# A change to a kernel

A Trainium2 kernel in raw Bass. Each change is traced through the code before it is run; then its result is given, and at the end why.

## The inputs

From the reference program:

~~~python
kernel_name = 'mk_adaln_ffn_d2_seqx_r4_87d449'
~~~

The reference program's inputs, by name, type and shape:

~~~text
x: float32 [64, 64, 1024]
cond_128: float32 [64, 128]
fside_S_0: float32 [64]
L0_cond_weight: float32 [64, 16, 9]
L0_cond_c_weight: float32 [64, 128]
L0_ffn_weight: float32 [1024, 1024]
L1_cond_W0: float32 [128, 128]
L1_cond_b0: float32 [128]
L1_cond_W1: float32 [128, 128]
L1_cond_b1: float32 [128]
L1_cond_W2: float32 [128, 8]
L1_cond_b2: float32 [8]
L1_cond_weight: float32 [8, 64, 64, 1]
L1_cond_bias_k: float32 [8, 64]
L1_ffn_W: float32 [1024, 1024]
L1_ffn_b: float32 [1024]
L1_ffn_A: float32 [1024, 32]
L1_ffn_Bmat: float32 [32, 1024]
L1_ffn_LiMEs: float32 [8, 32]
~~~

## The kernel

This version passes the check below. Parts that the changes do not touch are left out, as marked.

~~~python
from contextlib import ExitStack
import numpy as np
import concourse.bass as bass
from concourse import mybir
F32 = mybir.dt.float32
F16 = mybir.dt.float16
BF16 = mybir.dt.bfloat16
U32 = mybir.dt.uint32
I32 = mybir.dt.int32
ALU = mybir.AluOpType
ACT = mybir.ActivationFunctionType
AX = mybir.AxisListType
P = 128
B, CH, L = 64, 64, 1024
GRP, CG = 4, 16
TAPS = 9
PH = 8
MB = L // PH
MW = MB + 1
NT = B // 2
NL = L // P
HALF = L // 2
NK, HID = 8, 128
R, E = 32, 8
ZR = R + E
NTOK = B * CH
NANCH = NTOK // 2
NJ = NANCH // P
ZW = 64 + ZR
QMAX = 127.0
MAGIC = 12582912.0
EXPMASK = 0x7F800000
TOP = 13
RING = 6
KEPT = NT - RING
ORDER = tuple(range(KEPT, NT)) + tuple(range(KEPT))
NXB = 10
W_ABS, W_BOUND, W_SPLIT = 3, 11, 13
PACK = {}
PACK_W = 0
# ... lines 41 to 45 left out
def program(nc, x, x_phases, conv_taps, pack, w_nat, w_rows, w_q, mix_w, w_b, b_ffn, out):
    ctx = ExitStack()
    with ctx:
        ctx.enter_context(nc.allow_non_contiguous_dma(reason="small weights"))
        def sb(name, shape, dt):
            return ctx.enter_context(nc.sbuf_tensor(name, shape, dt))
        sems = {}
        def sem(name):
            if name not in sems:
                sems[name] = ctx.enter_context(nc.semaphore(name))
            return sems[name]
        def wait(eng, name, val):
            if val > 0:
                eng.wait_ge(sem(name), val)
# ... lines 60 to 84 left out
        b_rank = row_bias[0:R, :]
        ident = sb("ident", [P, P], F32)
        identb = sb("identb", [P, P], BF16)
        ones16 = sb("ones16", [P, 1], F16)
# ... lines 89 to 116 left out
        w_sum = sb("w_sum", [P, NL], F32)
        w_max = sb("w_max", [P, 1], F32)
        w_top = sb("w_top", [1, 1], F32)
        w_exp = sb("w_exp", [P, 1], F32)
        w_up = sb("w_up", [P, 1], F32)
# ... lines 122 to 150 left out
        ps = ctx.enter_context(nc.psum_tensor("ps", [P, 8 * 512], F32))
        def bank(n, k=1):
            return ps[:, n * 512:(n + k) * 512]
        ps_conv, ps_mix, ps_tr, ps_small, ps_dense = bank(0, 2), bank(2, 2), bank(4), bank(5), bank(6, 2)
        ps_trb = ps_tr.bitcast(BF16)
        ps_g = bank(2, 4)
        agg_dram = nc.dram_tensor("agg_scratch", [2, B, CH, 32], F32, kind="Internal").ap()
        aggb_dram = nc.dram_tensor("aggb_scratch", [B * CH], F32, kind="Internal").ap()
        x1_dram = nc.dram_tensor("x1_scratch", [NT, P, L], F32, kind="Internal").ap()
        x2_dram = nc.dram_tensor("x2_scratch", [KEPT, P, L], F32, kind="Internal").ap()
        def acc_bank(t, h):
            return bank(h) if t else bank(2 + h)
        def dense_bank(n, h):
            return bank(6 + h) if n % 2 == 0 else bank(h)
        def delta_bank(n, h):
            return bank(2 + 2 * (n % 2) + h)
        def x2_slot(n):
            return (KEPT + n) % RING
        def xb(n):
            s = n % NXB
            if s < 3:
                return x_ph[:, s, 0:L]
            return x_in[:, s - 3, :] if s < 6 else mix_late[:, s - 6, :]
# ... lines 174 to 177 left out
        def _(sp):
            def load_wq(o):
                sp.dma_start(wq_nat[:, o * L:(o + 1) * L], w_q[o * P:(o + 1) * P, :]).then_inc(sem(f"wq_loaded{o}"), 16)
            def load_phases(t):
                wait(sp, "conv_ready", t - 2)
                sp.dma_start(x_ph[:, t % 3, :], x_phases[t]).then_inc(sem(f"ph_loaded{t % 3}"), 16)
            def load_x(t):
                wait(sp, "x1_ready", 2 * (t - 2))
                sp.dma_start(x_in[:, t % 3, :], x_t[t]).then_inc(sem(f"x_loaded{t % 3}"), 16)
# ... lines 187 to 217 left out
            sp.wait_ge(sem("agg_b_saved"), 16)
            sp.dma_start(zT[64:ZW, :], aggb_dram.rearrange("(a n) -> a n", a=1).to_broadcast([ZR, NTOK])).then_inc(sem("z_bias_loaded"), 16)
            sp.dma_start(mixb_col[:, :], aggb_dram.rearrange("(t p) -> p t", p=P)).then_inc(sem("mixb_col_loaded"), 16)
            def save_x1(t):
                wait(sp, "x1_ready", 2 * t + 2)
                sp.dma_start(x1_dram[t], x1[:, t % 2, :]).then_inc(sem(f"x1_saved{t % 2}"), 16)
            def save_x2(t):
                wait(sp, "lo_ready", 2 * t + 2)
                sp.dma_start(x2_dram[t], ring[:, t % RING, :]).then_inc(sem(f"x2_moved{t % RING}"), 16)
            def load_w(j):
                if 2 <= j < NL + 2:
                    sp.wait_ge(sem("w_abs_ready"), j - 1)
                    sp.wait_ge(sem("w_sum_ready"), j - 1)
                elif j >= NL + 2:
                    sp.wait_ge(sem("w_lo_ready"), j - 1 - NL)
                k = j % NL
                sp.dma_start(wst[:, j % 2, :], (w_nat if j < NL else w_rows)[k * P:(k + 1) * P, :]).then_inc(sem(f"w_loaded{j % 2}"), 16)
# ... lines 235 to 246 left out
            def fetch_x2(n):
                t = ORDER[n]
                sp.wait_ge(sem("dense_ready"), 2 * (n - RING) + 2)
                sp.wait_ge(sem(f"x2_moved{t % RING}"), 16 * (t // RING + 1))
                sp.dma_start(ring[:, x2_slot(n), :], x2_dram[t]).then_inc(sem(f"x2_moved{x2_slot(n)}"), 16)
            load_phases(3)
            load_x(2)
            for c in range(1, NT + 2):
# ... lines 255 to 266 left out
                if c == 2:
                    sp.dma_start(bias_b[:, :], b_ffn.rearrange("(a l) -> a l", a=1).to_broadcast([P, L])).then_inc(sem("bias_loaded"), 16)
                if c == NT:
                    for n in range(3):
# ... lines 271 to 278 left out
        def _(pe):
            mm, tr = nc.tensor.matmul, nc.tensor.transpose
            def wq_transposed(o, h):
                pe.wait_ge(sem("wq_rounded"), o + 1)
                if o >= 1:
                    pe.wait_ge(sem("wqT_ready"), 2 * o - 1 + h)
                q = wq_nat[:, o * L:(o + 1) * L].rearrange("p (m e) -> p e m", e=PH)
                for p in range(4):
                    last = tr(bank(6 + h)[:, p * P:(p + 1) * P], q[:, 4 * h + p, :], ident[:, :])
                last.then_inc(sem("wqT_psum"), 1)
            def wq_scales_out(h):
                pe.wait_ge(sem("wq_rounded"), 4 * h + 4)
                pe.wait_ge(sem("agg_ready"), 4)
                if h == 0:
                    pe.wait_ge(sem("agg_b_ready"), 1)
                for o in range(4 * h, 4 * h + 4):
                    last = mm(ps_mix[:, o * P:(o + 1) * P], wq_scale[:, o:o + 1].to_broadcast([P, P]), ident[:, :], start=True, stop=True)
                last.then_inc(sem("wsc_psum"), 1)
            def agg_weights(j):
                if j >= 2:
                    pe.wait_ge(sem("agg_ready"), j - 1)
                else:
                    pe.wait_ge(sem("attT_ready"), 1)
                    pe.wait_ge(sem("kw_loaded"), 16)
                for h in range(2):
                    o = 32 * h + 8 * j
                    last = mm(bank(3 + j % 2)[h * B:(h + 1) * B, :], attT[:, :], kw[:, o * CH:(o + 8) * CH], start=True, stop=True)
                last.then_inc(sem("agg_psum"), 1)
            def conv(t):
# ... lines 308 to 310 left out
                for g in range(GRP):
                    if g % 2 == 0 and t > 2:
                        wait(pe, "f_ready", 2 * t - 3 + g // 2)
                    o = ps_conv[:, g * 2 * MB:(g + 1) * 2 * MB]
                    mm(o, conv_w[:, g, P:2 * P], xp[:, g, :, 0:MB], start=True, stop=False)
                    last = mm(o, conv_w[:, g, 0:P], xp[:, g, :, 1:MW], start=False, stop=True)
                last.then_inc(sem("conv_ready"), 1)
            def z_done(c):
                return max(2 * ((c - 2) // 2), 0)
            def row_total(t):
                wait(pe, "x1sum_ready", t + 1)
                wait(pe, "yinv_ready", min(t + 2, NT))
                top = x1sum[:, t % 2:t % 2 + 1].bitcast(BF16)[:, 1:2]
                mm(ps_small[:, 140:141], ones_b[:, :], top, start=True, stop=True).then_inc(sem("total_psum"), 1)
            def tokens_out(t):
                wait(pe, "yq_ready", t + 1)
                wait(pe, "yqT_ready", t)
                wait(pe, "z_ready", z_done(t + 1))
                if t == 0:
                    pe.wait_ge(sem("agg_ready"), 4)
                for s in range(8):
                    last = tr(ps_trb[:, s * P:(s + 1) * P], yq[:, s, :], identb[:, :])
                last.then_inc(sem("yqT_psum"), 1)
            def mix(t, h):
                if t == 0 and h == 0:
                    pe.wait_ge(sem("mixT_loaded"), 64)
                wait(pe, "x1_ready", 2 * t + 2)
                wait(pe, "lo_ready", 2 * t - 1 + h)
                for k in range(4):
                    ck = 4 * h + k
                    last = mm(ps_mix[:, ck * P:(ck + 1) * P], x1[:, t % 2, ck * P:(ck + 1) * P], mixT[:, t, :], start=True, stop=True)
                last.then_inc(sem("mix_ready"), 1)
            def int_product(t, h, lo=0, hi=PH):
                if lo == 0:
                    wait(pe, "yqT_ready", t + 1)
                    wait(pe, "f_ready", 2 * t - 1 + h)
                    if t == 0:
                        pe.wait_ge(sem("wqT_ready"), 8 * h + 8)
                        pe.wait_ge(sem("wsc_ready"), h + 1)
                    else:
                        wait(pe, "yb_ready", min(t + 2, NT))
                for p in range(lo, hi):
                    last = mm(acc_bank(t, h), yqT[:, p, :], wqT[:, p, h * HALF:(h + 1) * HALF], start=p == 0, stop=p == PH - 1)
                if hi == PH:
                    last.then_inc(sem("acc_ready"), 1)
            def max_rows(t):
                wait(pe, "rowmax_ready", t + 1)
                wait(pe, "bound_ready", 2 * (t - 2) + 1)
                tr(ps_small[0:8, 0:P], rowmax[:, :], ident[:, :]).then_inc(sem("rowmaxT_ready"), 1)
            def max_back(t):
                wait(pe, "chanmax_ready", t + 1)
                tr(ps_small[:, 128:136], chanmax_rep[:, :, :].rearrange("p a c -> p (a c)"), ident[0:8, 0:8]).then_inc(sem("max_psum"), 1)
            def z_bias_sums():
                pe.wait_ge(sem("z_w_ready"), 1)
                for n, c in ((0, 0), (1, 64)):
                    for k in range(NL):
                        last = mm(bank(6)[64:ZW, 0:1], z_w[:, k, c:c + ZR], ones16[:, 0:1],
                                  start=n == 0 and k == 0, stop=n == 1 and k == NL - 1)
                last.then_inc(sem("z_col_psum"), 1)
            def rank_pair(t):
                wait(pe, "lo_ready", 2 * t + 4)
                wait(pe, "z_ready", t)
                wait(pe, "yqT_ready", min(t + 3, NT))
                if t == 0:
                    pe.wait_ge(sem("z_w_ready"), 1)
                s = t % RING
                for k in range(NL):
                    mm(ps_tr[0:ZW, 0:2 * P], z_w[:, k, :], x2_cols[:, s:s + 2, 0, k, :], start=k == 0, stop=False, skip_group_check=True)
                for k in range(NL):
                    last = mm(ps_tr[0:ZR, 0:2 * P], z_w[:, k, 0:ZR], x2_cols[:, s:s + 2, 1, k, :],
                              start=False, stop=k == NL - 1, skip_group_check=True)
                last.then_inc(sem("z_psum"), 1)
            anchors = zT.rearrange("p (j a e) -> p j a e", a=P, e=2)
            def logits_out(j):
                wait(pe, "z_ready", 2 * j + 2)
                if j == 0:
                    pe.wait_ge(sem("gate_w_ready"), 1)
                    pe.wait_ge(sem("limesT_ready"), 1)
                o = 256 + j * 2 * E
                return mm(ps_small[:, o:o + 2 * E], anchors[0:ZR, j, :, 1], gate_w[:, :], start=True, stop=True)
            def dense(n, h, lo=0, hi=NL):
                if lo == 0:
                    if n == 0 and h == 0:
                        pe.wait_ge(sem("w_lo_ready"), NL)
                        pe.wait_ge(sem("wsum_ready"), 1)
                    if n == 1:
                        pe.wait_ge(sem("f_ready"), 2 * NT)
                    if n < RING:
                        pe.wait_ge(sem("lo_ready"), 2 * (KEPT + n) + 2)
                    else:
                        pe.wait_ge(sem(f"x2_moved{x2_slot(n)}"), 16 * (len(range(x2_slot(n), KEPT, RING)) + n // RING))
                    wait(pe, "folded", 2 * n - 3 + h)
                o = dense_bank(n, h)
                for k in range(lo, hi):
                    for i, (a, w) in enumerate(((0, 0), (0, 1), (1, 0))):
                        last = mm(o, x2_cols[:, x2_slot(n), a, k, :], ffn_wT[:, w, k, h * HALF:(h + 1) * HALF],
                                  start=k == 0 and i == 0, stop=k == NL - 1 and i == 2)
                if hi == NL:
                    last.then_inc(sem("dense_ready"), 1)
            def warm(n):
                for _ in range(n):
                    mm(bank(3)[:, 0:P], identb[:, :], identb[:, :], start=True, stop=True)
            pe.wait_ge(sem("ident_ready"), 2)
            warm(24)
            pe.wait_ge(sem("pack1_loaded"), 16)
            for g in range(GRP):
                last = mm(ps_small[:, 128 + g * B:128 + (g + 1) * B], pk[:, PACK["w_ctx"]][:, g * P:(g + 1) * P],
                          pk[:, PACK["condT"]], start=True, stop=True)
            last.then_inc(sem("ctx_psum"), 1)
            mm(bank(2)[:, 0:B], pk[:, PACK["mw0"]], pk[:, PACK["condT"]], start=True, stop=True).then_inc(sem("mlp_psum"), 1)
            pe.wait_ge(sem("h_act"), 1)
            mm(bank(2)[:, 64:64 + B], pk[:, PACK["mw1"]], h0[:, :], start=True, stop=True).then_inc(sem("mlp_psum"), 1)
            pe.wait_ge(sem("h_act"), 2)
            mm(bank(2)[0:B, 128:128 + NK], h1[:, :], pk[:, PACK["mw2"]], start=True, stop=True).then_inc(sem("mlp_psum"), 1)
            pe.wait_ge(sem("conv_w_loaded"), 16)
            conv(0)
            wq_transposed(0, 0)
            wq_transposed(0, 1)
            pe.wait_ge(sem("att_ready"), 1)
            tr(bank(2)[0:NK, 192:192 + B], att[:, :], ident[0:B, 0:B]).then_inc(sem("mlp_psum"), 1)
            wq_transposed(1, 0)
            wq_transposed(1, 1)
            warm(16)
            max_rows(0)
            conv(1)
            max_back(0)
            agg_weights(0)
            agg_weights(1)
            wq_transposed(2, 0)
            wq_transposed(2, 1)
            pe.wait_ge(sem("pack2_loaded"), 16)
            mm(bank(2)[0:B, 256:256 + CH], attT[:, :], pk[0:NK, PACK["mixb"]], start=True, stop=True).then_inc(sem("agg_b_psum"), 1)
            tr(bank(2)[0:R, 384:384 + E], pk[0:E, PACK["limes"]], ident[0:E, 0:E]).then_inc(sem("limesT_psum"), 1)
            agg_weights(2)
            agg_weights(3)
            wq_transposed(3, 0)
            wq_transposed(3, 1)
            wq_transposed(4, 0)
            wq_transposed(4, 1)
            max_rows(1)
            tokens_out(0)
            wq_scales_out(0)
            max_back(1)
            wq_transposed(5, 0)
            wq_transposed(5, 1)
            wq_transposed(6, 0)
            wq_transposed(6, 1)
            int_product(0, 0)
            wq_transposed(7, 0)
            wq_transposed(7, 1)
            wq_scales_out(1)
            conv(2)
            int_product(0, 1)
            pe.wait_ge(sem("s_max_ready"), 5)
            pe.wait_ge(sem("yinv_ready"), 2)
            tr(ps_small[0:5, 160:288], s_max[:, :], ident[:, :]).then_inc(sem("s_top_psum"), 1)
            logits_at = {c: [] for c in range(W_BOUND + 1, NT)}
            j = 0
            for c in logits_at:
                while 2 * j + 2 <= z_done(c - 1) and len(logits_at[c]) < 2:
                    logits_at[c].append(j)
                    j += 1
            for c in range(2, NT):
                if c > 2:
                    conv(c)
                if c == 2:
                    pe.wait_ge(sem("s_top_ready"), 1)
                    mm(ps_small[:, 300:305], s_top[:, 0:1].to_broadcast([5, P]), ident[0:5, 0:5], start=True, stop=True).then_inc(sem("s_top_psum"), 1)
                if c == 2:
                    tokens_out(c - 1)
                    pe.wait_ge(sem("s_scale_ready"), 1)
                if c > W_BOUND:
                    wait(pe, "yinv_ready", c)
                    for j in logits_at[c]:
                        logits_out(j)
                row_total(c - 2)
                if c == W_BOUND:
                    pe.wait_ge(sem("w_max_ready"), 1)
                    tr(ps_small[0:1, 160:288], w_max[:, :], ident[:, :]).then_inc(sem("w_top_psum"), 1)
                if c > 2:
                    tokens_out(c - 1)
                if c == W_BOUND:
                    pe.wait_ge(sem("bound_ready"), 2 * (c - 2) + 1)
                    pe.wait_ge(sem("w_top_ready"), 1)
                    mm(ps_small[:, 300:301], w_top[:, 0:1].to_broadcast([1, P]), ident[0:1, 0:1], start=True, stop=True).then_inc(sem("w_top_psum"), 1)
                mix(c - 2, 0)
                mix(c - 2, 1)
                int_product(c - 1, 0, 0, 3)
                max_rows(c)
                int_product(c - 1, 0, 3, 8)
                max_back(c)
                int_product(c - 1, 1)
                if c == 2:
                    z_bias_sums()
                if c % 2 == 1:
                    rank_pair(c - 3)
                if c == W_BOUND:
                    pe.wait_ge(sem("w_sum_ready"), NL)
                    for o in range(NL):
                        last = mm(ps_dense[:, o * P:(o + 1) * P], w_sum[:, o:o + 1].to_broadcast([P, P]), ident[:, :], start=True, stop=True)
                    last.then_inc(sem("wsum_psum"), 1)
            dense(0, 0, 0, 5)
            row_total(NT - 2)
            tokens_out(NT - 1)
            mix(NT - 2, 0)
            mix(NT - 2, 1)
            dense(0, 0, 5, 8)
            int_product(NT - 1, 0)
            int_product(NT - 1, 1)
            dense(0, 1, 0, 4)
            row_total(NT - 1)
            mix(NT - 1, 0)
            mix(NT - 1, 1)
            dense(0, 1, 4, 8)
            dense(1, 0, 0, 2)
            pe.wait_ge(sem("bound_ready"), 2 * NT - 1)
            logits_out(NJ - 2)
            rank_pair(NT - 2)
            dense(1, 0, 2, 5)
            logits_out(NJ - 1).then_inc(sem("logits_psum"), 1)
            dense(1, 0, 5, 8)
            pe.wait_ge(sem("gmax_ready"), 2)
            tr(ps_small[0:2, 0:P], gmx[:, 0:2], ident[:, :]).then_inc(sem("g_top_psum"), 1)
            dense(1, 1, 0, 2)
            pe.wait_ge(sem("g_top_ready"), 1)
            mm(ps_small[:, 128:130], g_top[:, 0:1].to_broadcast([2, P]), ident[0:2, 0:2], start=True, stop=True).then_inc(sem("g_top_psum"), 1)
            dense(1, 1, 2, 8)
            dense(2, 0)
            dense(2, 1)
            pe.wait_ge(sem("gate_ready"), 1)
            for j in range(NJ):
                last = tr(ps_g[0:E, j * P:(j + 1) * P], gate[:, 7, j, :], ident[:, :])
            last.then_inc(sem("gateT_psum"), 1)
            dense(3, 0, 0, 5)
            for k in (3, 0, 1, 2):
                pe.wait_ge(sem("gateT_ready"), 2)
                mm(ps_g[0:R, k * 512:(k + 1) * 512], limes_n[:, :], gateT[k // 2][:, (k % 2) * 512:(k % 2 + 1) * 512],
                   start=True, stop=True).then_inc(sem("pmix_psum"), 1)
            dense(3, 0, 5, 8)
            dense(3, 1)
            dense(4, 0, 0, 3)
            pe.wait_ge(sem("z_max_ready"), 4)
            tr(ps_small[0:NT, 0:R], z_max[:, :], ident[0:R, 0:R]).then_inc(sem("z_top_psum"), 1)
            dense(4, 0, 3, 5)
            pe.wait_ge(sem("z_top_ready"), 1)
            mm(ps_small[:, 128:128 + NT], z_top[:, 0:1].to_broadcast([NT, P]), ident[0:NT, 0:NT], start=True, stop=True).then_inc(sem("z_top_psum"), 1)
            dense(4, 0, 5, 8)
            def delta(n):
                t = ORDER[n]
                pe.wait_ge(sem("z_parts_ready"), (t // 8 + 1) % 4 + 1)
                if n < 2:
                    pe.wait_ge(sem("b_parts_ready"), 2)
                    pe.wait_ge(sem("z_exp_ready"), 1)
                wait(pe, "out_ready", 2 * (n - 1))
                for h in range(2):
                    last = mm(delta_bank(n, h), z_parts[:, t * P:(t + 1) * P], b_parts[:, h * HALF:(h + 1) * HALF], start=True, stop=True)
                last.then_inc(sem("delta_ready"), 1)
            dense(4, 1)
            delta(0)
            for n in range(5, 8):
                dense(n, 0)
                delta(2 * n - 9)
                dense(n, 1)
                if n < 7:
                    delta(2 * n - 8)
            for n in range(8, NT):
                if n < NT - 1:
                    dense(n, 0)
                    delta(n - 2)
                    dense(n, 1)
                else:
                    dense(n, 0)
                    delta(n - 2)
                    delta(n - 1)
                    dense(n, 1, 0, 2)
                    delta(n)
                    dense(n, 1, 2, 8)
        @block.scalar
        def _(act):
            A = nc.scalar.activation
            def wq_out(o):
                for h in range(2):
                    act.wait_ge(sem("wqT_psum"), 2 * o + h + 1)
                    A(wqT[:, 4 * h:4 * h + 4, o * P:(o + 1) * P], bank(6 + h).rearrange("p (e c) -> p e c", e=4),
                      ACT.Identity, bias=neg_magic[:, 0:1]).then_inc(sem("wqT_ready"), 1)
            def wsc_out(h):
                act.wait_ge(sem("wsc_psum"), h + 1)
                A(wsc_b[:, h * HALF:(h + 1) * HALF], bank(2 + h), ACT.Copy).then_inc(sem("wsc_ready"), 1)
            def agg_out(j):
                act.wait_ge(sem("agg_psum"), j + 1)
                A(agg[:, :, 8 * j:8 * j + 8].rearrange("b i o -> b o i"),
                  bank(3 + j % 2).rearrange("b (o i) -> b o i", o=8), ACT.Copy).then_inc(sem("agg_ready"), 1)
            def row_sums(t):
                wait(act, "x1_ready", 2 * t + 2)
                wait(act, "total_psum", t - 1)
                wait(act, "x1sum_ready", t)
                wait(act, "w_sum_ready", min(t + 2 - W_ABS, NL))
                A(abs_junk[:, :], x1[:, t % 2, :], ACT.Abs, accum_out=x1sum[:, t % 2:t % 2 + 1]).then_inc(sem("x1sum_ready"), 1)
            def tokens_sb(t):
                wait(act, "yqT_psum", t + 1)
                wait(act, "acc_ready", 2 * t)
                A(yqT[:, :, :].rearrange("m p (s c) -> m s p c", s=8),
                  ps_trb.rearrange("m (s p c) -> m s p c", s=8, p=PH), ACT.Copy).then_inc(sem("yqT_ready"), 1)
            def high(t, h):
                wait(act, "mix_ready", 2 * t + 1 + h)
                if h == 0:
                    wait(act, "t_ready", 2 * t + 2)
                    if t >= RING:
                        act.wait_ge(sem("z_psum"), (t - RING) // 2 + 1)
                        act.wait_ge(sem(f"x2_moved{t % RING}"), 16 * (t // RING))
                A(x2_cols[:, t % RING, 0, 4 * h:4 * h + 4, :].rearrange("p c t -> p (c t)"), bank(2 + h),
                  ACT.Copy, scale=t_up[:, t % 4:t % 4 + 1]).then_inc(sem("hi_ready"), 1)
            def scale_rows(t):
                wait(act, "yinv_ready", t + 1)
                wait(act, "yq_ready", t)
                for s in range(8):
                    last = A(yv[:, s, :], yb[:, s, :], ACT.Copy, scale=yinv[:, s:s + 1])
                last.then_inc(sem("yv_ready"), 1)
            def w_abs(k):
                act.wait_ge(sem(f"w_loaded{k % 2}"), 16 * (k // 2 + 1))
                act.wait_ge(sem("x1sum_ready"), k + W_ABS - 1)
                A(abs_junk[:, :], wst[:, k % 2, :], ACT.Abs, accum_out=w_part[:, k:k + 1]).then_inc(sem("w_abs_ready"), 1)
            def w_sums(k):
                act.wait_ge(sem("w_abs_ready"), k + 1)
                A(abs_junk[:, :], wst[:, k % 2, :], ACT.Copy, accum_out=w_sum[:, k:k + 1]).then_inc(sem("w_sum_ready"), 1)
            def w_high(k):
                act.wait_ge(sem("w_scale_ready"), 2)
                act.wait_ge(sem(f"w_loaded{k % 2}"), 16 * ((NL + k) // 2 + 1))
                A(ffn_wT[:, 0, k, :], wst[:, k % 2, :], ACT.Copy, scale=w_up[:, 0:1]).then_inc(sem("w_hi_ready"), 1)
            def token_bias(n):
                if n == 0:
                    act.wait_ge(sem("mixb_col_loaded"), 16)
                    act.wait_ge(sem("wsum_ready"), 1)
                wait(act, "xb_fixed", n)
                t = ORDER[n]
                A(row_bias[:, :], wsum_b[:, :], ACT.Copy, scale=mixb_col[:, t:t + 1]).then_inc(sem("row_bias_ready"), 1)
            def z_bias(k):
                if k == 0:
                    act.wait_ge(sem("z_bias_loaded"), 16)
                    act.wait_ge(sem("z_col_ready"), 1)
                cols = zT[64:ZW, k * 1024:(k + 1) * 1024]
                A(cols, cols, ACT.Copy, scale=z_col[64:ZW, :]).then_inc(sem("z_bias_ready"), 1)
# ... lines 653 to 684 left out
            for c in range(2, NT):
# ... lines 686 to 705 left out
                if 0 <= c - W_ABS < NL:
                    w_sums(c - W_ABS)
                if c == W_BOUND + 1:
                    act.wait_ge(sem("wsum_psum"), 1)
                    A(wsum_b[:, :], ps_dense, ACT.Copy).then_inc(sem("wsum_ready"), 1)
# ... lines 711 to 733 left out
            def z_high(i, k):
                act.wait_ge(sem("z_scaled"), i + 1)
                for n in range(2):
                    A(z_parts[n * R:(n + 1) * R, k * 1024:(k + 1) * 1024], zT[0:R, k * 1024:(k + 1) * 1024], ACT.Copy).then_inc(sem("z_high"), 1)
            def store(n):
                act.wait_ge(sem("out_ready"), 2 * n + 2)
                act.dma_start(out_t[ORDER[n]], xb(n)).then_inc(sem(f"xb_moved{n % NXB}"), 16)
# ... lines 741 to 764 left out
        def _(pool):
            g = nc.gpsimd
            g.memset(ident[:, :], 0.0).then_inc(sem("ident_zero"), 1)
            g.memset(identb[:, :], 0.0).then_inc(sem("ident_zero"), 1)
            pool.wait_ge(sem("ident_zero"), 2)
            for m in (ident, identb):
                g.affine_select(out=m[:, :], in_=m[:, :], compare_op=ALU.not_equal, fill=1.0, base=0,
                                pattern=[[-1, P]], channel_multiplier=1).then_inc(sem("ident_ready"), 1)
            g.memset(neg_magic[:, :], -MAGIC).then_inc(sem("magic_ready"), 1)
            def mixT_zero(e):
                g.memset(mixT[e * CH:(e + 1) * CH, :, (1 - e) * CH:(2 - e) * CH], 0.0).then_inc(sem("mixT_zeroed"), 1)
# ... lines 776 to 783 left out
            def add_layer0(t, h):
                wait(pool, "f_ready", 2 * t + h + 1)
                if h == 0:
                    wait(pool, f"x_loaded{t % 3}", 16 * (t // 3 + 1))
                    wait(pool, "mix_ready", 2 * t - 2)
                    wait(pool, "x1sum_ready", t - 1)
                    wait(pool, f"x1_saved{t % 2}", 16 * (t // 2))
                s = slice(h * HALF, (h + 1) * HALF)
                g.tensor_tensor(x1[:, t % 2, s], x_in[:, t % 3, s], f16[:, s], ALU.add).then_inc(sem("x1_ready"), 1)
            def w_low(k):
                pool.wait_ge(sem("w_hi_ready"), k + 1)
                src = wst[:, k % 2, :]
                g.tensor_scalar(src, src, w_up[:, 0:1], None, ALU.mult).then_inc(sem("w_scaled"), 1)
                pool.wait_ge(sem("w_scaled"), k + 1)
                g.tensor_tensor(ffn_wT[:, 1, k, :], src, ffn_wT[:, 0, k, :], ALU.subtract).then_inc(sem("w_lo_ready"), 1)
            def add_biases(n):
                if n == 0:
                    pool.wait_ge(sem("bias_loaded"), 16)
                pool.wait_ge(sem(f"xb_moved{n % NXB}"), 32 * (n // NXB) + 16)
                g.tensor_tensor(xb(n), xb(n), bias_b[:, :], ALU.add).then_inc(sem("xb_biased"), 1)
                pool.wait_ge(sem("xb_biased"), n + 1)
                pool.wait_ge(sem("row_bias_ready"), n + 1)
                g.tensor_tensor(xb(n), xb(n), row_bias[:, :], ALU.add).then_inc(sem("xb_fixed"), 1)
# ... lines 807 to 819 left out
        def _(dve):
            v = nc.vector
            chain = [0]
            def link(ins):
                chain[0] += 1
                ins.then_inc(sem("vector_chain"), 1)
                dve.wait_ge(sem("vector_chain"), chain[0])
            dve.wait_ge(sem("ident_ready"), 2)
            v.memset(gate_w[:, :], 0.0).then_inc(sem("gate_w_zeroed"), 1)
            dve.wait_ge(sem("gate_w_zeroed"), 1)
            v.tensor_copy(gate_w[R:ZR, 0:E], ident[R:ZR, R:ZR]).then_inc(sem("gate_w_ready"), 1)
            v.tensor_reduce(set_mask[:, :], ident[:, :].rearrange("p (s c) -> p s c", c=CG), AX.X, ALU.add).then_inc(sem("masks_ready"), 1)
            def wq_maxima(o):
                dve.wait_ge(sem(f"wq_loaded{o}"), 16)
                v.tensor_reduce(wq_max[:, o:o + 1], wq_nat[:, o * L:(o + 1) * L], AX.X, ALU.max, apply_absolute_value=True).then_inc(sem("wq_max_ready"), 1)
            def wq_scales(o):
                dve.wait_ge(sem("wq_max_ready"), o + 1)
                v.tensor_scalar(wq_scale[:, o:o + 1], wq_max[:, o:o + 1], 1.0 / QMAX, 1e-30, ALU.mult, ALU.max).then_inc(sem("wq_scale_ready"), 1)
            def wq_inverse(o):
                dve.wait_ge(sem("wq_scale_ready"), o + 1)
                v.reciprocal(wq_inv[:, o:o + 1], wq_scale[:, o:o + 1]).then_inc(sem("wq_inv_ready"), 1)
            def wq_round(o):
                dve.wait_ge(sem("wq_inv_ready"), o + 1)
                s = wq_nat[:, o * L:(o + 1) * L]
                v.tensor_scalar(s, s, wq_inv[:, o:o + 1], MAGIC, ALU.mult, ALU.add).then_inc(sem("wq_rounded"), 1)
            def channel_bias():
                dve.wait_ge(sem("ctx_psum"), 1)
                v.tensor_tensor(ybias[:, :, :].rearrange("p b g -> p g b"), ps_small[:, 128:128 + GRP * B].rearrange("p (g b) -> p g b", g=GRP),
                                pk[:, PACK["fside"]].unsqueeze(2).to_broadcast([P, GRP, B]), ALU.add).then_inc(sem("ybias_ready"), 1)
                dve.wait_ge(sem("ybias_ready"), 1)
            def attention_logits():
                dve.wait_ge(sem("mlp_psum"), 3)
                v.tensor_tensor(att[:, :], bank(2)[0:B, 128:128 + NK], pk[0:B, PACK["mb2"]], ALU.add).then_inc(sem("att_logits_ready"), 1)
                dve.wait_ge(sem("att_logits_ready"), 1)
                v.tensor_reduce(att_s[:, 0:1], att[:, :], AX.X, ALU.max, negate=True).then_inc(sem("att_logits_ready"), 1)
            def attention():
                dve.wait_ge(sem("att_exp_ready"), 1)
                link(v.tensor_reduce(att_s[:, 1:2], att_e[:, :], AX.X, ALU.add))
                link(v.reciprocal(att_s[:, 2:3], att_s[:, 1:2]))
                v.tensor_scalar(att[:, :], att_e[:, :], att_s[:, 2:3], None, ALU.mult).then_inc(sem("att_ready"), 1)
            def small_maxima():
                link(v.memset(s_max[:, :], 0.0))
                dve.wait_ge(sem("pack2_loaded"), 16)
                dve.wait_ge(sem("flat_loaded"), 32)
                for n, src in enumerate((pk[:, PACK["w8"]], pk[:, PACK["a"]], pk[0:E, PACK["limes"]], b_flat[:, :], kw_flat[:, :])):
                    v.tensor_reduce(s_max[0:E if n == 2 else P, n:n + 1], src, AX.X, ALU.max, apply_absolute_value=True).then_inc(sem("s_max_ready"), 1)
            def small_scales():
                dve.wait_ge(sem("s_top_psum"), 2)
                v.tensor_scalar(scal[:, 0:1], ps_small[:, 304:305], 1.0, None, ALU.mult).then_inc(sem("scal_ready"), 1)
                link(v.tensor_scalar(s_exp[:, :], ps_small[:, 300:304], 1e-20, None, ALU.max))
                link(v.tensor_scalar(s_exp[:, :].bitcast(U32), s_exp[:, :].bitcast(U32), EXPMASK, None, ALU.bitwise_and))
                v.tensor_scalar(s_up[:, :].bitcast(I32), s_exp[:, :].bitcast(I32), -1.0, float((254 + TOP) << 23), ALU.mult, ALU.add).then_inc(sem("s_scale_ready"), 1)
                v.tensor_scalar(s_down[:, :].bitcast(I32), s_exp[:, :].bitcast(I32), float(-(TOP << 23)), None, ALU.add).then_inc(sem("s_scale_ready"), 1)
                dve.wait_ge(sem("scal_ready"), 1)
                dve.wait_ge(sem("s_scale_ready"), 2)
            def rank_weights():
                dve.wait_ge(sem("rank_hi_ready"), 2)
                v.scalar_tensor_tensor(z_w[:, :, 64:64 + R], pk[:, PACK["a"]].rearrange("p (k r) -> p k r", k=NL), s_up[:, 1:2],
                                       z_w[:, :, 0:R], ALU.mult, ALU.subtract)
                v.scalar_tensor_tensor(z_w[:, :, 64 + R:64 + ZR], pk[:, PACK["w8"]].rearrange("p (k r) -> p k r", k=NL), s_up[:, 0:1],
                                       z_w[:, :, R:ZR], ALU.mult, ALU.subtract).then_inc(sem("z_w_ready"), 1)
            def delta_weights():
                dve.wait_ge(sem("rank_hi_ready"), 4)
                v.scalar_tensor_tensor(b_parts[R:2 * R, :], b_rank, s_up[0:R, 3:4], b_parts[0:R, :], ALU.mult, ALU.subtract).then_inc(sem("b_parts_ready"), 1)
                v.tensor_scalar(limes_n[:, :], pk[0:E, PACK["limes"]], s_up[0:E, 2:3], 2.0 ** -(TOP + 1), ALU.mult, ALU.mult).then_inc(sem("b_parts_ready"), 1)
            def conv_bias(t):
                wait(dve, "conv_ready", t + 1)
                wait(dve, "yv_ready", t)
                v.tensor_tensor(yb[:, :, :].rearrange("p (b g) m -> p b g m", b=2), ps_conv.rearrange("p (g b m) -> p b g m", g=GRP, b=2),
                                ybias[:, 2 * t:2 * t + 2, :].unsqueeze(3).to_broadcast([P, 2, GRP, MB]), ALU.add).then_inc(sem("yb_ready"), 1)
            def row_max(t):
                wait(dve, "yb_ready", t + 1)
                wait(dve, "rowmaxT_ready", t)
                v.tensor_reduce(rowmax[:, :], yb[:, :, :], AX.X, ALU.max, apply_absolute_value=True).then_inc(sem("rowmax_ready"), 1)
            def chan_max(t):
                wait(dve, "rowmaxT_ready", t + 1)
                wait(dve, "max_psum", t)
                v.tensor_reduce(chanmax[:, :], ps_small[0:8, 0:P].rearrange("p (a c) -> p c a", a=PH), AX.X, ALU.max).then_inc(sem("chanmax_half"), 1)
                wait(dve, "chanmax_half", t + 1)
                v.tensor_copy(chanmax_rep[:, :, :], chanmax[:, :].unsqueeze(1).to_broadcast([8, PH, CG])).then_inc(sem("chanmax_ready"), 1)
            def scales(t):
                wait(dve, "max_psum", t + 1)
                v.tensor_scalar(yscale[:, :], ps_small[:, 128:136], 1.0 / QMAX, 1e-30, ALU.mult, ALU.max).then_inc(sem("yscale_ready"), 1)
                v.tensor_tensor_reduce(tok_junk[:, :], ps_small[:, 128:136], set_mask[:, :], scale=1.0 / QMAX, scalar=0.0,
                                       op0=ALU.mult, op1=ALU.add, accum_out=tok_scale[:, t % 4:t % 4 + 1]).then_inc(sem("tok_scale_ready"), 1)
                wait(dve, "yscale_ready", t + 1)
                wait(dve, "tok_scale_ready", t + 1)
                wait(dve, "yv_ready", t)
                v.reciprocal(yinv[:, :], yscale[:, :]).then_inc(sem("yinv_ready"), 1)
            def rounded(t):
                wait(dve, "yv_ready", t + 1)
                wait(dve, "yqT_psum", t)
                v.tensor_scalar(yq[:, :, :].rearrange("p s m -> p (s m)"), yv[:, :, :].rearrange("p s m -> p (s m)"), MAGIC, -MAGIC,
                                ALU.add, ALU.add).then_inc(sem("yq_ready"), 1)
            def layer0(t, h):
                wait(dve, "acc_ready", 2 * t + h + 1)
                if t == 0:
                    dve.wait_ge(sem("wsc_ready"), h + 1)
                wait(dve, "tok_scale_ready", t + 1)
                wait(dve, "x1_ready", 2 * t + h - 1)
                s = slice(h * HALF, (h + 1) * HALF)
                v.scalar_tensor_tensor(f16[:, s], acc_bank(t, h), tok_scale[:, t % 4:t % 4 + 1], wsc_b[:, s], ALU.mult, ALU.mult).then_inc(sem("f_ready"), 1)
            def tile_bound(t):
                wait(dve, "total_psum", t + 1)
                v.tensor_scalar(bound[:, 0:1], ps_small[:, 140:141], scal[:, 0:1], 1e-20, ALU.mult, ALU.max).then_inc(sem("bound_ready"), 1)
            def tile_scale(t):
                wait(dve, "bound_ready", 2 * t + 1)
                v.tensor_scalar(bound[:, 1:2].bitcast(U32), bound[:, 0:1].bitcast(U32), EXPMASK, None, ALU.bitwise_and).then_inc(sem("bound_ready"), 1)
                wait(dve, "bound_ready", 2 * t + 2)
                v.tensor_scalar(t_up[:, t % 4:t % 4 + 1].bitcast(I32), bound[:, 1:2].bitcast(I32), -1.0, float((254 + TOP) << 23), ALU.mult, ALU.add).then_inc(sem("t_ready"), 1)
                v.tensor_scalar(t_down[:, t:t + 1].bitcast(I32), bound[:, 1:2].bitcast(I32), float(-(TOP << 23)), None, ALU.add).then_inc(sem("t_ready"), 1)
            def low(t, h):
                wait(dve, "hi_ready", 2 * t + h + 1)
                v.scalar_tensor_tensor(x2_cols[:, t % RING, 1, 4 * h:4 * h + 4, :].rearrange("p k t -> p (k t)"), bank(2 + h),
                                       t_up[:, t % 4:t % 4 + 1], x2_cols[:, t % RING, 0, 4 * h:4 * h + 4, :].rearrange("p k t -> p (k t)"),
                                       ALU.mult, ALU.subtract).then_inc(sem("lo_ready"), 1)
            def rank_out(t):
                for i in range(2):
                    wait(dve, "z_psum", t // 2 + 1)
                    wait(dve, "t_ready", 2 * t + 4)
                    wait(dve, "z_bias_ready", t // 8 + 1)
                    wait(dve, "z_ready", t + i)
                    cols = slice((t + i) * P, (t + i + 1) * P)
                    v.scalar_tensor_tensor(z_lo[:, :], ps_tr[64:ZW, i * P:(i + 1) * P], t_down[64:ZW, t + i:t + i + 1], zT[64:ZW, cols],
                                           ALU.mult, ALU.add).then_inc(sem("z_lo_ready"), 1)
                    wait(dve, "z_lo_ready", t + i + 1)
                    v.scalar_tensor_tensor(zT[0:ZR, cols], ps_tr[0:ZR, i * P:(i + 1) * P], t_down[0:ZR, t + i:t + i + 1],
                                           z_lo[:, :], ALU.mult, ALU.add).then_inc(sem("z_ready"), 1)
            def fold(n, h):
                dve.wait_ge(sem("dense_ready"), 2 * n + h + 1)
                dve.wait_ge(sem("xb_fixed"), n + 1)
                t = ORDER[n]
                buf = xb(n)[:, h * HALF:(h + 1) * HALF]
                v.scalar_tensor_tensor(buf, dense_bank(n, h), unscale[:, t:t + 1], buf, ALU.mult, ALU.add).then_inc(sem("folded"), 1)
            wq_maxima(0)
            wq_scales(0)
            wq_maxima(1)
            wq_inverse(0)
            wq_scales(1)
            wq_round(0)
            wq_inverse(1)
            channel_bias()
            wq_round(1)
            attention_logits()
            attention()
            wq_maxima(2)
            wq_scales(2)
            conv_bias(0)
            wq_inverse(2)
            row_max(0)
            wq_round(2)
            wq_maxima(3)
            wq_scales(3)
            dve.wait_ge(sem("masks_ready"), 1)
            chan_max(0)
            wq_inverse(3)
            wq_maxima(4)
            wq_round(3)
            wq_scales(4)
            scales(0)
            wq_inverse(4)
            wq_maxima(5)
            wq_round(4)
            wq_scales(5)
            conv_bias(1)
            wq_inverse(5)
            row_max(1)
            wq_round(5)
            wq_maxima(6)
            wq_scales(6)
            rounded(0)
            wq_inverse(6)
            chan_max(1)
            wq_round(6)
            wq_maxima(7)
            wq_scales(7)
            scales(1)
            wq_inverse(7)
            small_maxima()
            wq_round(7)
            layer0(0, 0)
            rounded(1)
            layer0(0, 1)
            for c in range(2, NT):
                if c > 2:
                    rounded(c - 1)
                if c >= 4 and c % 2 == 0:
                    rank_out(c - 4)
                if c == 2:
                    dve.wait_ge(sem("s_top_psum"), 1)
                    v.tensor_reduce(s_top[:, :], ps_small[0:5, 160:288], AX.X, ALU.max).then_inc(sem("s_top_ready"), 1)
                conv_bias(c)
                if c == 2:
                    small_scales()
                if c == W_BOUND:
                    dve.wait_ge(sem("w_top_psum"), 1)
                    v.tensor_reduce(w_top[:, :], ps_small[0:1, 160:288], AX.X, ALU.max).then_inc(sem("w_top_ready"), 1)
                tile_bound(c - 2)
                if c == W_BOUND:
                    dve.wait_ge(sem("w_top_psum"), 2)
                    link(v.tensor_scalar(w_exp[:, :], ps_small[:, 300:301], 1e-20, None, ALU.max))
                row_max(c)
                tile_scale(c - 2)
                if c == W_BOUND:
                    link(v.tensor_scalar(w_exp[:, :].bitcast(U32), w_exp[:, :].bitcast(U32), EXPMASK, None, ALU.bitwise_and))
                    v.tensor_scalar(w_up[:, :].bitcast(I32), w_exp[:, :].bitcast(I32), -1.0, float((254 + TOP) << 23), ALU.mult, ALU.add).then_inc(sem("w_scale_ready"), 1)
                    v.tensor_scalar(w_down[:, :].bitcast(I32), w_exp[:, :].bitcast(I32), float(-(TOP << 23)), None, ALU.add).then_inc(sem("w_scale_ready"), 1)
                if c == 2:
                    rank_weights()
                chan_max(c)
                low(c - 2, 0)
                scales(c)
                if c % 2:
                    low(c - 2, 1)
                    layer0(c - 1, 0)
                else:
                    layer0(c - 1, 0)
                    low(c - 2, 1)
                layer0(c - 1, 1)
                if c == 8:
                    delta_weights()
                if c == W_BOUND - 1:
                    dve.wait_ge(sem("w_abs_ready"), NL)
                    v.tensor_reduce(w_max[:, :], w_part[:, :], AX.X, ALU.max).then_inc(sem("w_max_ready"), 1)
            rank_out(NT - 4)
            rounded(NT - 1)
            tile_bound(NT - 2)
            tile_scale(NT - 2)
            low(NT - 2, 0)
            low(NT - 2, 1)
            layer0(NT - 1, 0)
            layer0(NT - 1, 1)
            tile_bound(NT - 1)
            tile_scale(NT - 1)
            dve.wait_ge(sem("t_ready"), 2 * NT)
            dve.wait_ge(sem("w_scale_ready"), 2)
            link(v.tensor_scalar(unscale[:, :], t_down[:, :], w_down[:, 0:1], None, ALU.mult))
            low(NT - 1, 0)
            low(NT - 1, 1)
            fold(0, 0)
            fold(0, 1)
            rank_out(NT - 2)
            dve.wait_ge(sem("logits_psum"), 1)
            logits = ps_small[:, 256:512].rearrange("p (j w e) -> p j w e", w=2, e=E)
            h_log, d_log, lg, ex, pr, mk, wt, gt = (gate[:, n] for n in range(8))
            flat = lambda a: a.rearrange("p j e -> p (j e)")
            link(v.tensor_scalar(h_log, logits[:, :, 0, :], s_down[:, 0:1], None, ALU.mult))
            v.tensor_scalar(d_log, logits[:, :, 1, :], s_down[:, 1:2], None, ALU.mult).then_inc(sem("logits_read"), 1)
            dve.wait_ge(sem("bias_loaded"), 16)
            link(v.tensor_tensor(h_log, h_log, bias_b[:, 0:E].unsqueeze(1).to_broadcast([P, NJ, E]), ALU.add))
            v.tensor_reduce(gmx[:, 0:1], h_log, AX.XY, ALU.max, apply_absolute_value=True).then_inc(sem("gmax_ready"), 1)
            dve.wait_ge(sem("logits_read"), 1)
            v.tensor_reduce(gmx[:, 1:2], d_log, AX.XY, ALU.max, apply_absolute_value=True).then_inc(sem("gmax_ready"), 1)
            dve.wait_ge(sem("g_top_psum"), 1)
            v.tensor_reduce(g_top[:, :], ps_small[0:2, 0:P], AX.X, ALU.max).then_inc(sem("g_top_ready"), 1)
            fold(1, 0)
            dve.wait_ge(sem("g_top_psum"), 2)
            link(v.tensor_scalar(gmx[:, 4:6], ps_small[:, 128:130], 1e-6, None, ALU.max))
            link(v.reciprocal(gmx[:, 6:8], gmx[:, 4:6]))
            link(v.tensor_scalar(flat(h_log), flat(h_log), gmx[:, 6:7], 0.5, ALU.mult, ALU.mult))
            link(v.tensor_scalar(flat(d_log), flat(d_log), gmx[:, 7:8], 0.5, ALU.mult, ALU.mult))
            link(v.tensor_tensor(lg, h_log, d_log, ALU.add))
            link(v.tensor_reduce(gsm[:, 0, :], lg, AX.X, ALU.max))
            v.tensor_tensor(lg, lg, gsm[:, 0, :].unsqueeze(2).to_broadcast([P, NJ, E]), ALU.subtract).then_inc(sem("gate_in_ready"), 1)
            dve.wait_ge(sem("gate_exp_ready"), 1)
            link(v.tensor_reduce(gsm[:, 1, :], ex, AX.X, ALU.add))
            link(v.reciprocal(gsm[:, 2, :], gsm[:, 1, :]))
            link(v.tensor_tensor(pr, ex, gsm[:, 2, :].unsqueeze(2).to_broadcast([P, NJ, E]), ALU.mult))
            for j in range(NJ):
                last = v.max(top8[:, j, :], pr[:, j, :])
            link(last)
            v.tensor_tensor(mk, pr, top8[:, :, 1:2].to_broadcast([P, NJ, E]), ALU.subtract).then_inc(sem("gate_in_ready"), 1)
            dve.wait_ge(sem("gate_exp_ready"), 2)
            link(v.tensor_scalar(flat(mk), flat(mk), 1.0, None, ALU.add))
            link(v.reciprocal(flat(mk), flat(mk)))
            link(v.tensor_tensor(wt, pr, mk, ALU.mult))
            link(v.tensor_reduce(gsm[:, 3, :], wt, AX.X, ALU.add))
            link(v.tensor_scalar(gsm[:, 4, :], gsm[:, 3, :], 1e-9, None, ALU.add))
            link(v.reciprocal(gsm[:, 5, :], gsm[:, 4, :]))
            v.tensor_tensor(gt, wt, gsm[:, 5, :].unsqueeze(2).to_broadcast([P, NJ, E]), ALU.mult).then_inc(sem("gate_ready"), 1)
            fold(1, 1)
            fold(2, 0)
            fold(2, 1)
            def z_mixed(i, k):
                dve.wait_ge(sem("pmix_psum"), i + 1)
                zk = zT[0:R, k * 1024:(k + 1) * 1024].rearrange("p (a e) -> p a e", e=2)
                link(v.tensor_tensor(zk, zk, ps_g[0:R, k * 512:(k + 1) * 512].unsqueeze(2).to_broadcast([R, 512, 2]), ALU.mult))
                v.tensor_reduce(z_max[:, 8 * k:8 * k + 8], zT[0:R, k * 1024:(k + 1) * 1024].rearrange("p (t c) -> p t c", c=P),
                                AX.X, ALU.max, apply_absolute_value=True).then_inc(sem("z_max_ready"), 1)
            z_mixed(0, 3)
            z_mixed(1, 0)
            z_mixed(2, 1)
            z_mixed(3, 2)
            fold(3, 0)
            dve.wait_ge(sem("z_top_psum"), 1)
            v.tensor_reduce(z_top[:, :], ps_small[0:NT, 0:R], AX.X, ALU.max).then_inc(sem("z_top_ready"), 1)
            fold(3, 1)
            dve.wait_ge(sem("z_top_psum"), 2)
            v.tensor_scalar(z_exp[:, :], ps_small[:, 128:128 + NT], 1e-20, None, ALU.max).then_inc(sem("z_exp_ready"), 1)
            dve.wait_ge(sem("z_exp_ready"), 1)
            link(v.tensor_scalar(z_exp[:, :].bitcast(U32), z_exp[:, :].bitcast(U32), EXPMASK, None, ALU.bitwise_and))
            link(v.tensor_scalar(z_up[:, :].bitcast(I32), z_exp[:, :].bitcast(I32), -1.0, float((254 + TOP) << 23), ALU.mult, ALU.add))
            def z_scale(k):
                zk = zT[0:R, k * 1024:(k + 1) * 1024].rearrange("p (t c) -> p t c", c=P)
                v.tensor_tensor(zk, zk, z_up[0:R, 8 * k:8 * k + 8].unsqueeze(2).to_broadcast([R, 8, P]), ALU.mult).then_inc(sem("z_scaled"), 1)
            def z_low(i, k):
                dve.wait_ge(sem("z_high"), 2 * i + 2)
                s = slice(k * 1024, (k + 1) * 1024)
                v.tensor_tensor(z_parts[2 * R:3 * R, s], zT[0:R, s], z_parts[0:R, s], ALU.subtract).then_inc(sem("z_parts_ready"), 1)
            def finish(n, hs=(0, 1), inc="out_ready"):
                dve.wait_ge(sem("delta_ready"), n + 1)
                t = ORDER[n]
                if inc == "out_ready":
                    dve.wait_ge(sem("folded"), 2 * n + hs[-1] + 1)
                for h in hs:
                    buf = xb(n)[:, h * HALF:(h + 1) * HALF]
                    v.scalar_tensor_tensor(buf, delta_bank(n, h), unscale_d[:, t:t + 1], buf, ALU.mult, ALU.add).then_inc(sem(inc), 1)
# ... lines 1137 to 1175 left out
def kernel(**inputs):
# ... lines 1177 to 1190 left out
    rows = dict(
        condT=f["cond_128"].T,
        w_ctx=_np.broadcast_to(f["L0_cond_c_weight"].T.reshape(P, GRP, 1, CG), (P, GRP, PH, CG)).reshape(P, GRP * P),
        fside=_np.tile(f["fside_S_0"].reshape(GRP, CG).T, (PH, 1)),
# ... lines 1195 to 1207 left out
    for name, a in laid.items():
        a = _np.ascontiguousarray(a)
        arrays[f"in_{name}"] = a
        args.append(nc.dram_tensor(f"in_{name}", a.shape, _mybir.dt.from_np(a.dtype), kind="ExternalInput").ap())
    args.append(nc.dram_tensor("out", (B, CH, L), F32, kind="ExternalOutput").ap())
# ... lines 1213 to 1216 left out
~~~

## The check

Each version is built for the chip and then run in the instruction-level simulator with its race detector on. The run must end, and the outputs must be finite and agree with the reference within bounds. A version can fail by a data race, a semaphore race, a deadlock, NaN or inf, wrong values, a read of memory that it has not written, or a refusal by the build. The simulator fills memory that was never written with NaN and refuses most reads of bytes that still belong to an earlier tile.

## Change 1, to the kernel above

~~~diff
--- before.py
+++ after.py
@@ -464,7 +464,7 @@
             pe.wait_ge(sem("s_max_ready"), 5)
             pe.wait_ge(sem("yinv_ready"), 2)
             tr(ps_small[0:5, 160:288], s_max[:, :], ident[:, :]).then_inc(sem("s_top_psum"), 1)
-            logits_at = {c: [] for c in range(W_BOUND + 1, NT)}
+            logits_at = {c: [] for c in range(W_BOUND + 2, NT)}
             j = 0
             for c in logits_at:
                 while 2 * j + 2 <= z_done(c - 1) and len(logits_at[c]) < 2:
@@ -479,20 +479,16 @@
                 if c == 2:
                     tokens_out(c - 1)
                     pe.wait_ge(sem("s_scale_ready"), 1)
-                if c > W_BOUND:
+                if c == W_BOUND + 1:
+                    wait(pe, "yinv_ready", c)
+                    pe.wait_ge(sem("w_top_ready"), 1)
+                    mm(ps_small[:, 300:301], w_top[:, 0:1].to_broadcast([1, P]), ident[0:1, 0:1], start=True, stop=True).then_inc(sem("w_top_psum"), 1)
+                if c > W_BOUND + 1:
                     wait(pe, "yinv_ready", c)
                     for j in logits_at[c]:
                         logits_out(j)
                 row_total(c - 2)
-                if c == W_BOUND:
-                    pe.wait_ge(sem("w_max_ready"), 1)
-                    tr(ps_small[0:1, 160:288], w_max[:, :], ident[:, :]).then_inc(sem("w_top_psum"), 1)
-                if c > 2:
-                    tokens_out(c - 1)
-                if c == W_BOUND:
-                    pe.wait_ge(sem("bound_ready"), 2 * (c - 2) + 1)
-                    pe.wait_ge(sem("w_top_ready"), 1)
-                    mm(ps_small[:, 300:301], w_top[:, 0:1].to_broadcast([1, P]), ident[0:1, 0:1], start=True, stop=True).then_inc(sem("w_top_psum"), 1)
+                tokens_out(c - 1)
                 mix(c - 2, 0)
                 mix(c - 2, 1)
                 int_product(c - 1, 0, 0, 3)
@@ -502,6 +498,10 @@
                 int_product(c - 1, 1)
                 if c == 2:
                     z_bias_sums()
+                if c == W_BOUND:
+                    pe.wait_ge(sem("w_max_ready"), 1)
+                    wait(pe, "yinv_ready", c + 1)
+                    tr(ps_small[0:1, 160:288], w_max[:, :], ident[:, :]).then_inc(sem("w_top_psum"), 1)
                 if c % 2 == 1:
                     rank_pair(c - 3)
                 if c == W_BOUND:
@@ -1015,12 +1015,12 @@
                     dve.wait_ge(sem("w_top_psum"), 1)
                     v.tensor_reduce(w_top[:, :], ps_small[0:1, 160:288], AX.X, ALU.max).then_inc(sem("w_top_ready"), 1)
                 tile_bound(c - 2)
-                if c == W_BOUND:
+                if c == W_BOUND + 1:
                     dve.wait_ge(sem("w_top_psum"), 2)
                     link(v.tensor_scalar(w_exp[:, :], ps_small[:, 300:301], 1e-20, None, ALU.max))
                 row_max(c)
                 tile_scale(c - 2)
-                if c == W_BOUND:
+                if c == W_BOUND + 1:
                     link(v.tensor_scalar(w_exp[:, :].bitcast(U32), w_exp[:, :].bitcast(U32), EXPMASK, None, ALU.bitwise_and))
                     v.tensor_scalar(w_up[:, :].bitcast(I32), w_exp[:, :].bitcast(I32), -1.0, float((254 + TOP) << 23), ALU.mult, ALU.add).then_inc(sem("w_scale_ready"), 1)
                     v.tensor_scalar(w_down[:, :].bitcast(I32), w_exp[:, :].bitcast(I32), float(-(TOP << 23)), None, ALU.add).then_inc(sem("w_scale_ready"), 1)
@@ -1036,6 +1036,9 @@
                     layer0(c - 1, 0)
                     low(c - 2, 1)
                 layer0(c - 1, 1)
+                if c == W_BOUND:
+                    dve.wait_ge(sem("w_top_psum"), 1)
+                    v.tensor_reduce(w_top[:, :], ps_small[0:1, 160:288], AX.X, ALU.max).then_inc(sem("w_top_ready"), 1)
                 if c == 8:
                     delta_weights()
                 if c == W_BOUND - 1:
~~~

### Trace

Step 1. The hunks in order.
- PE, `logits_at`: keys now run from `W_BOUND + 2` = 13 to 31. This touches `ps_small` columns 256 to 479.
- PE, loop head: at c = 12 a new block waits `yinv_ready` and `w_top_ready`, then writes `ps_small[:, 300:301]` and increments `w_top_psum`. Logits begin at c = 13. The c = 11 transpose and broadcast are gone from the row_total area, and `tokens_out(c - 1)` becomes unconditional.
- PE, loop tail: at c = 11, after `z_bias_sums`, waits on `w_max_ready` and `yinv_ready` 12, then the transpose into `ps_small[0:1, 160:288]` with the first increment of `w_top_psum`.
- DVE, middle: the `w_exp`, `w_up` and `w_down` work moves from c = 11 to c = 12.
- DVE, tail: at c = 11 a wait for `w_top_psum` 1 and a `tensor_reduce` into `w_top` are added.

Step 2. Does `logits_at` still cover every j? NJ = 2048 / 128 = 16, and j = 14 and 15 are issued after the loop. At c = 13, `z_done(12)` = 10 admits j up to 4, and the cap of two takes j = 0 and 1. At c = 14, `z_done(13)` = 10 gives j = 2 and 3. At c = 31, `z_done(30)` = 28 admits 2j + 2 <= 28, so j <= 13. Nineteen keys with two places each hold 14 entries easily. Coverage of 0 to 13 is intact.

Step 3. Does unconditional `tokens_out(c - 1)` repeat work at c = 2? The context line above the new block reads `if c == 2: tokens_out(c - 1)`. The old second call was under `if c > 2`. Now c = 2 calls `tokens_out(1)` twice, so `yqT_psum` gets one increment more than before. The copies would be of the same `yq` data, but later `yqT_psum` waits such as `yqT_psum` >= t + 1 in `tokens_sb` would be met one transpose early. The second call at c = 2 waits `yq_ready` 2, `yqT_ready` 1 and `z_ready` 0, all reachable, so it does not block.

Step 4. What follows from the extra count? After c = 2 the value is 3: one for t = 0 and two for t = 1. ACT's `tokens_sb(2)` waits for `yqT_psum` 3, which is met before `tokens_out(2)` at c = 3. Its other printed wait, `acc_ready` 4, is met by `int_product(1, 1)` at the end of c = 2. So ACT may read `ps_trb` while the transposes of t = 2 are being written, and nothing printed orders them. Also at c = 2, `tokens_sb(1)` is released by count 2, and the second set of eight transposes writes bank 4 while it reads. The second call waits only for `yqT_ready` 1, which is `tokens_sb(0)`. This is a PE write against an ACT read of bank 4 at t = 1, and the Trainium skill's PSUM page states that two engines on one bank and quadrant at once are a collision. Between the two calls PE waits for `s_scale_ready` 1 and, in `row_total(0)`, `x1sum_ready` 1 and `yinv_ready` 2. None of these names the read by `tokens_sb(1)`. The left-out ACT loop decides when that read falls, but PE has no wait on its end.

Step 5. Is the DVE side consistent with the moved transpose? The hunk at 1015 begins with two context lines, `dve.wait_ge(sem("w_top_psum"), 1)` and the `tensor_reduce` into `w_top`. The line just above them in the kernel is `if c == W_BOUND:`, and no hunk changes it. So the early reduce stays at c = 11, between `conv_bias(11)` and `tile_bound(9)`, and the tail copy is an addition.

Step 6. DVE at c = 11, if reached. `rounded(10)` runs, `rank_out` is skipped because c is odd, `conv_bias(11)` runs, and then DVE waits for `w_top_psum` 1. The only printed increments of that semaphore are PE's, at the tail of c = 11 and the head of c = 12.

Step 7. PE at c = 11. `conv(11)` needs `f_ready` 19 and 20, both given by `layer0(9, *)` in DVE's c = 10. `row_total(9)` needs `x1sum_ready` 10 and `yinv_ready` 11, which `scales(10)` gives. `tokens_out(10)` needs `yq_ready` 11, from `rounded(10)`. `mix(9, *)` needs `lo_ready` 17 and 18, given in c = 10 by `low(8, *)`. `int_product(10, 0, 0, 3)` needs `yb_ready` 12, from `conv_bias(11)`, already past. Then `max_rows(11)` does `wait(pe, "rowmax_ready", t + 1)`, that is 12, and `bound_ready` 19.

Step 8. Who supplies those two values? `rowmax_ready` 12 comes from `row_max(11)`, and `bound_ready` 19 from `tile_bound(9)`. Both stand after DVE's wait of step 6. PE's first increment of `w_top_psum` stands after `max_rows(11)`, `max_back(11)` and `int_product(10, 1)`. PE waits for DVE's `row_max(11)`, DVE waits for PE's transpose, and each engine's own stream is blocked. The cycle has no other exit. The extra `yqT_psum` count of step 3 does not help, since it is a different semaphore.

Step 9. The remaining places. `w_max_ready` 1 is supplied at DVE's c = 10 after `w_abs_ready` 8, so the old producer is in time. PE's `yinv_ready` 12 at the tail needs `scales(11)`, also behind the blocked wait. At c = 12, `ps_small` column 300 belongs to logits j = 2 (288 to 303), which is first written at c = 14, so that move is sound in itself. The new `w_exp` read at c = 12 waits for `w_top_psum` 2. Operands are unchanged in kind, and no tensor grows.

Step 10. Weighing. The cycle at c = 11 is certain on every schedule. The duplicate `tokens_out(1)` of steps 3 and 4 is an unordered access at c = 2, earlier in program order, but it depends on the `if c > 2` removal. That guard must be reread: the c = 2 block stays as context and the new line has no guard, so the doubled call is real. The accesses come long before c = 11. `tokens_sb(1)` is released by the first call's increment, and the second set of transposes is held by `x1sum_ready` 1, among other waits. That one is from `row_sums(0)`, on the same ACT queue, and its place relative to `tokens_sb(1)` is in left-out lines. If `row_sums(0)` follows `tokens_sb(1)` there, in-order ACT work covers the c = 2 overlap. The read for t = 2 can be held similarly by where ACT's left-out loop places it, for instance behind work needing later values. So the race is possible, while the hang is certain. The forecast is a deadlock at c = 11, with a race at bank 4 as the rival.

Verdict before the run: it deadlocks (chance of passing: 2 in 100).

### Result

The version failed with a data race.

~~~text
PsumBankConflict: PSUM bank conflict (core 0): PE WRITE(ps) and the earlier Activation READ(ps) both use PSUM bank 4, partitions 0-31, and nothing orders them: the earlier instruction is Activation instruction #47 and engine PE is only synchronized with Activation instructions through #46.
Prior Instruction I-5097 : ACT Activation wait:S[acc_ready]>=2 out=[dt.bfloat16@yqT_set:[[1024, 128], [16, 8], [128, 8], [1, 16]]] in=[dt.bfloat16@ps_set+4096:[[8192, 128], [1, 1024]], 0, 1, 0] func=ActivationFunctionType.Copy  update:S[yqT_ready]++1
Current Instruction I-802 :  PE Matmult wait:S[yqT_ready]>=1 out=[dt.bfloat16@ps_set+4096:[[8192, 128], [1, 128]]] in=[dt.bfloat16@identb_set:[[128, 128], [1, 128]], dt.bfloat16@yq_set:[[1024, 128], [1, 128]]] start_tensor_calc=True stop_tensor_calc=True is_transpose=True tile_size=(128, 128) tile_position=(0, 0) 
~~~

## Trying a fix

Steps 3 and 4 found it: the unguarded `tokens_out(c - 1)` repeats t = 1; I-802, waiting `yqT_ready` 1, writes bank 4 against I-5097, `tokens_sb(1)` with `acc_ready` 2, Activation #47. Restore `if c > 2:`. Steps 5 to 8's stale early reduce must also go, or c = 11 deadlocks.

~~~diff
--- before.py
+++ after.py
@@ -489,5 +489,6 @@
                         logits_out(j)
                 row_total(c - 2)
-                tokens_out(c - 1)
+                if c > 2:
+                    tokens_out(c - 1)
                 mix(c - 2, 0)
                 mix(c - 2, 1)
@@ -1012,7 +1013,4 @@
                 if c == 2:
                     small_scales()
-                if c == W_BOUND:
-                    dve.wait_ge(sem("w_top_psum"), 1)
-                    v.tensor_reduce(w_top[:, :], ps_small[0:1, 160:288], AX.X, ALU.max).then_inc(sem("w_top_ready"), 1)
                 tile_bound(c - 2)
                 if c == W_BOUND + 1:
~~~

Each tile is transposed once again, so `yqT_psum` counts match their waits. At c = 11 DVE reaches `scales(11)`, PE's tail transpose follows `yinv_ready` 12, and the tail reduce releases the broadcast at c = 12. `max_rows(12)` waits for `row_max(12)`, which follows the `w_exp` read, so bank 5 stays ordered. The remaining risk is a left-out ACT wait on `w_scale_ready`, now supplied at c = 12; `W_SPLIT` = 13 makes that likely safe. Chance of passing: 90 in 100.

The patched version passed the check.

The pass confirms that the two hunks together clear the reported conflict and let c = 11 finish. No run tested either hunk alone, and the patched version was not run on a chip. The guard restores one ordered call per tile and adds no further order. The moved transpose and broadcast stay; nothing of the change's aim is given up. The forecast's "left-out ACT wait" is printed, in `w_high`; only its call site is left out, so its place was guessed.

## Why change 1 failed

The deciding rule, from the Trainium skill's PSUM page, is that two engines' accesses to one bank and quadrant must be ordered. Before the change, `if c > 2:` protected these lines: the next writer, `tokens_out(2)`, waits `yqT_ready` 2. For the second fault, a wait must not stand before work that its own producer awaits.

A chip can be harmed: the page says overlapping accesses raise `PSUM_COLLISION` and colliding reads mostly return wrong data.

The trace in hindsight. Steps 3 and 4 reached the cause. Step 10 chose wrongly: "the race is possible, while the hang is certain". It supposed that `row_sums(0)` might follow `tokens_sb(1)` on ACT. PE had waited for `x1sum_ready` 1 and was still synchronized only through the instruction before the read, which refutes that cover.

The printed code favoured the race. The second call's own wait stops at `yqT_ready` 1, no PE wait printed between the two calls names the end of `tokens_sb(1)`, and the pair comes nine trips before c = 11. Even had c = 2 been covered, the surplus count met the `yqT_psum` wait of `tokens_sb(2)` before `tokens_out(2)`, as step 4 noted. A hang at c = 11 could be met first only if every such pair were closed.

The cycle of steps 5 to 8 holds in the code, but no run showed it: the failing run stopped earlier, and the patched version lacks the early DVE wait.

To carry over. When a guard is dropped from a call inside a loop, list every other call made on the excluded trip. For a repeated call, check that its waits cover the reader released by the first call, and weigh that early unordered pair before a hang many trips later.
